# A change to a kernel

A Trainium2 kernel in Tile. Each change is traced through the code before it is run; then its result is given, and at the end why.

## The inputs

The reference program's inputs, by name, type and shape:

~~~text
L0_attn_x: float32 [32, 512, 256]
L0_attn_Wq: float32 [256, 256]
L0_attn_bq: float32 [256]
L0_attn_Wk: float32 [256, 256]
L0_attn_bk: float32 [256]
L0_attn_Wv: float32 [256, 256]
L0_attn_bv: float32 [256]
L0_attn_Wp: float32 [256, 256]
L0_attn_bp: float32 [256]
L0_attn_Wo: float32 [256, 256]
L0_attn_bo: float32 [256]
L0_attn_u: float32 [1, 16, 1, 16]
L0_attn_v: float32 [1, 16, 1, 16]
L0_ffn_gate_w: float32 [256, 8]
L0_ffn_w1: float32 [8, 256, 1024]
L0_ffn_w2: float32 [8, 1024, 256]
~~~

## The kernel

This version passes the check below. Parts that the changes do not touch are left out, as marked.

~~~python
from collections import deque
from contextlib import ExitStack
import numpy as np
import concourse.bass as bass
from concourse import mybir
from concourse._compat import with_exitstack
from concourse.masks import make_identity
F32 = mybir.dt.float32
F32R = mybir.dt.float32r
BF16 = mybir.dt.bfloat16
U32 = mybir.dt.uint32
AF = mybir.ActivationFunctionType
ALU = mybir.AluOpType
AX = mybir.AxisListType
PSUM = bass.MemoryType.PSUM
DRAM = bass.MemoryType.DRAM
P = 128
EPS = 1e-5
BQ, BK, U, V, BP = range(5)
Q_SLOTS = (0, 0, 0, 1, 1, 2)
K_SLOTS = (0, 1, 2, 0, 1, 0)
SLOTS = 6
GELU_A = 0.7978845608028654
GELU_B = 0.044715
@with_exitstack
def attn_moe_kernel(
    ctx: ExitStack,
    tc,
# ... lines 29 to 43 left out
):
    nc = tc.nc
    B, S, D = x.shape
    E, _, FF = w1.shape
    H, HD = 16, 16
    NB = S // P
    DC = D // P
    FC = FF // P
    CAP = 2 * S // E
    RW = D + E
    VW = HD + 1
    assert (S, D, E, CAP, FC) == (512, 256, 8, P, 8) and B % 16 == 0
    const = ctx.enter_context(tc.tile_pool(name="const", bufs=1))
    dram = ctx.enter_context(tc.tile_pool(name="dram", bufs=1, space=DRAM))
    ident = const.tile([P, P], F32, name="ident")
    make_identity(nc, ident)
    cl = const.tile([P, 5, 2], F32, name="cl")
    nc.sync.dma_start(cl, cols)
    bvb = const.tile([P, D], F32, name="bvb")
    nc.sync.dma_start(bvb, bv.partition_broadcast(P))
    bob = const.tile([P, 1, D], F32, name="bob")
    nc.sync.dma_start(bob[:, 0, :], bo.partition_broadcast(P))
    qb = const.tile([P, DC], F32, name="qb")
    nc.vector.tensor_tensor(qb, cl[:, BQ, :], cl[:, U, :], ALU.add)
    nc.vector.tensor_scalar(qb, qb, 0.25, None, ALU.mult)
    idx = [const.tile([P, P], U32, name=f"idx_{k}") for k in range(B // 16)]
    rows = [dram.tile([S, RW], F32, name=f"rows_{b}", tag=f"rows_{b}") for b in range(B)]
    moe = [dram.tile([S, D], F32, name=f"moe_{b}", tag=f"moe_{b}") for b in range(B)]
    park = [dram.tile([S, D], F32, name=f"park_{b}", tag=f"park_{b}") for b in range(B)]
    wts = {
        n: [const.tile([P, DC, D], F32R, name=f"{n}_{h}") for h in ("hi", "lo")]
        for n in ("wq", "wk", "wv", "wo")
    }
    pst = const.tile([SLOTS * HD + 3, H, S], BF16, name="pst")
    qst = [const.tile([SLOTS * HD + 3, 4, S], BF16, name=f"qst_{i}") for i in range(3)]
    kst = [const.tile([SLOTS * HD, 4, S], BF16, name=f"kst_{i}") for i in range(3)]
    for t in qst:
        nc.vector.memset(t[SLOTS * HD :], 1.0)
    zero = const.tile([P, 1, P], F32, name="zero")
    nc.gpsimd.memset(zero, 0.0)
    vts = [const.tile([P, NB, H * VW + 15], F32, name=f"vt_{i}") for i in range(2)]
    for t in vts:
        nc.gpsimd.memset(t, 1.0)
    with ExitStack() as ph:
        sp = ph.enter_context(tc.tile_pool(name="set", bufs=2))
        s1 = ph.enter_context(tc.tile_pool(name="set1", bufs=1))
        ps = ph.enter_context(tc.tile_pool(name="ps_set", bufs=2, space=PSUM))
        def headwise(t):
            return t.rearrange("p k (h c x) -> p k c h x", h=8, c=2)
        for name, src in (("wq", wq), ("wk", wk), ("wv", wv), ("wo", wo)):
            raw = sp.tile([P, DC, D], F32, tag="wraw", name=f"{name}_raw")
            nc.sync.dma_start(raw, src.rearrange("(c p) d -> p c d", p=P))
            if name in ("wq", "wk"):
                srt = sp.tile([P, DC, 2, 8, HD], F32, tag="wsrt", name=f"{name}_srt")
# ... lines 98 to 106 left out
        raw = sp.tile([P, DC, D], F32, tag="wraw", name="wp_raw")
        nc.sync.dma_start(raw, wp.rearrange("(c p) d -> p c d", p=P))
        wps = sp.tile([P, DC, 2, 8, HD], F32, tag="wsrt", name="wp_srt")
        for k in range(DC):
            nc.vector.tensor_copy(wps[:, k], headwise(raw)[:, k])
        sn = s1.tile([P, DC, S], F32, name="sn")
        nc.sync.dma_start(sn, sinu.rearrange("(c p) s -> p c s", p=P))
        hm = s1.tile([P, DC, H], F32, name="hm")
        nc.sync.dma_start(hm, hmask)
        vmu = s1.tile([P, DC], F32, name="vmu")
        nc.vector.tensor_tensor(vmu, cl[:, V, :], cl[:, U, :], ALU.subtract)
        def thirds(src, n, name):
            parts = []
            for i in range(3):
                t = s1.tile([n, S], BF16, name=f"{name}_{i}")
                nc.vector.tensor_copy(t, src)
                if i < 2:
                    nc.vector.tensor_tensor(src, src, t, ALU.subtract)
                parts.append(t)
            return parts
        posT = []
        for c in range(DC):
            pp = ps.tile([P, S], F32, tag="pp", name=f"pp_{c}")
# ... lines 130 to 134 left out
            t = s1.tile([P, S], F32, name=f"posT_{c}")
# ... lines 136 to 138 left out
        pc = ps.tile([P, S], F32, tag="pp", name="pcr")
        for c in range(DC):
            nc.tensor.matmul(pc[:H], hm[:, c, :], posT[c], start=(c == 0), stop=(c == DC - 1))
        cr = s1.tile([H, S], F32, name="cr")
        nc.vector.tensor_copy(cr, pc[:H])
        crd = dram.tile([3, H, S], BF16, name="crd")
# ... lines 145 to 148 left out
        for c in range(DC):
            pd = dram.tile([3, P, S], BF16, name=f"posd_{c}")
# ... lines 151 to 156 left out
    m1 = ctx.enter_context(tc.tile_pool(name="m1", bufs=1))
    m2 = ctx.enter_context(tc.tile_pool(name="m2", bufs=2))
    m3 = ctx.enter_context(tc.tile_pool(name="m3", bufs=3))
    psc = ctx.enter_context(tc.tile_pool(name="sc", bufs=4))
    pet = ctx.enter_context(tc.tile_pool(name="et", bufs=5))
    dsc = ctx.enter_context(tc.tile_pool(name="dsc", bufs=3, space=DRAM))
    ps_s = ctx.enter_context(tc.tile_pool(name="ps_s", bufs=3, space=PSUM))
    ps_t = ctx.enter_context(tc.tile_pool(name="ps_t", bufs=2, space=PSUM))
    ps_h = ctx.enter_context(tc.tile_pool(name="ps_h", bufs=2, space=PSUM))
    ps_a = ctx.enter_context(tc.tile_pool(name="ps_a", bufs=1, space=PSUM))
    G = 2
    def routing():
        with ExitStack() as ph:
            r1 = ph.enter_context(tc.tile_pool(name="rt1", bufs=1))
            r2 = ph.enter_context(tc.tile_pool(name="rt2", bufs=2))
            r3 = ph.enter_context(tc.tile_pool(name="rt3", bufs=3))
            gw = r1.tile([P, DC, E], F32, name="gw")
            nc.sync.dma_start(gw, gate_w.rearrange("(c p) e -> p c e", p=P))
            neghalf = r1.tile([P, G * NB], F32, name="neghalf")
            nc.gpsimd.memset(neghalf, -0.5)
            keys = r1.tile([P, S], F32, name="keys")
            nc.gpsimd.iota(
                keys, [[-1, S]], base=S, channel_multiplier=0, allow_small_or_imprecise_dtypes=True
            )
            prs = [r1.tile([P, NB, 16, E], F32, name=f"pr_{k}") for k in range(B // 16)]
            def route(g):
                xg = r3.tile([P, G, NB, RW], F32, tag="xg", name=f"xg_{g}")
                for b in range(G):
                    nc.sync.dma_start(
                        xg[:, b, :, :D], x[g * G + b].rearrange("(t p) d -> p t d", p=P)
                    )
                st = r2.tile([P, G * NB, 6], F32, tag="st", name=f"st_{g}")
                mv = r2.tile([P, G * NB, 2], F32, tag="mv", name=f"mv_{g}")
                for i in range(G * NB):
                    nc.vector.bn_stats(st[:, i, :], xg[:, i // NB, i % NB, :D])
                    nc.vector.bn_aggr(mv[:, i, :], st[:, i, :])
                    if i % 4 == 3:
                        yield 1600
                var = r2.tile([P, G * NB], F32, tag="var", name=f"var_{g}")
                nc.vector.tensor_scalar(var, mv[:, :, 1], EPS, None, ALU.add)
                rstd = r2.tile([P, G * NB], F32, tag="rstd", name=f"rstd_{g}")
                nc.gpsimd.tensor_tensor(rstd, var, neghalf, ALU.pow)
                yield 400
                logits = ps_a.tile([P, NB, G, E], F32, tag="acc", name=f"lg_{g}")
                for b in range(G):
                    for h in range(2):
                        for t in range(2 * h, 2 * h + 2):
                            i = b * NB + t
                            nc.vector.tensor_scalar(
                                xg[:, b, t, :D], xg[:, b, t, :D], mv[:, i, 0:1],
                                rstd[:, i : i + 1], ALU.subtract, ALU.mult,
                            )
                        pt = ps_h.tile([P, DC, 256], F32, tag="h", name=f"rxT_{g}_{b}_{h}")
                        for dc in range(DC):
                            for t in range(2):
                                nc.tensor.transpose(
                                    pt[:, dc, t * P : (t + 1) * P],
                                    xg[:, b, 2 * h + t, dc * P : (dc + 1) * P], ident,
                                )
                        xnT = r2.tile([P, DC, 256], F32, tag="xnT", name=f"rxnT_{g}_{b}_{h}")
                        nc.scalar.copy(xnT, pt)
                        for t in range(2):
                            for dc in range(DC):
                                nc.tensor.matmul(
                                    logits[:, 2 * h + t, b, :], xnT[:, dc, t * P : (t + 1) * P],
                                    gw[:, dc, :], start=(dc == 0), stop=(dc == DC - 1),
                                )
                        yield 1400
                pr = r2.tile([P, NB * G, E], F32, tag="pr", name=f"prg_{g}")
                lf = r2.tile([P, NB * G, E], F32, tag="lf", name=f"lf_{g}")
                nc.scalar.copy(lf, logits.rearrange("p t b e -> p (t b) e"))
                red = r2.tile([P, NB * G, 1], F32, tag="red", name=f"red_{g}")
                nc.vector.tensor_reduce(red, lf, AX.X, ALU.max)
                nc.vector.tensor_tensor(pr, lf, red.to_broadcast([P, NB * G, E]), ALU.subtract)
                nc.scalar.activation(pr, pr, AF.Exp)
                tot = r2.tile([P, NB * G, 1], F32, tag="tot", name=f"tot_{g}")
                nc.vector.tensor_reduce(tot, pr, AX.X, ALU.add)
                nc.vector.reciprocal(tot, tot)
                k, g0 = divmod(g * G, 16)
                prk = prs[k][:, :, g0 : g0 + G, :]
                nc.vector.tensor_tensor(
                    prk, pr.rearrange("p (t b) e -> p t b e", t=NB),
                    tot.rearrange("p (t b) o -> p t b o", t=NB).to_broadcast([P, NB, G, E]),
                    ALU.mult,
                )
                for b in range(G):
                    nc.vector.tensor_scalar(xg[:, b, :, D:], prk[:, :, b, :], 0.5, None, ALU.mult)
                    nc.sync.dma_start(
                        rows[g * G + b].rearrange("(t p) d -> p t d", p=P), xg[:, b]
                    )
                yield 1600
            def choose(k):
                plane = ps_h.tile([P, NB, P], F32, tag="h", name=f"plane_{k}")
                for t in range(NB):
                    nc.tensor.transpose(
                        plane[:, t, :], prs[k][:, t].rearrange("p b e -> p (b e)"), ident
                    )
                left = r2.tile([P, S], F32, tag="left", name=f"left_{k}")
                nc.vector.tensor_copy(left, plane.rearrange("p t q -> p (t q)"))
                yield 800
                for r in range(CAP // 8):
                    m8 = r2.tile([P, 8], F32, tag="m8", name=f"m8_{k}_{r}")
                    nc.vector.max(m8, left)
                    rest = r2.tile([P, S], F32, tag="left", name=f"left_{k}_{r}")
                    nc.vector.match_replace(rest, m8, left, -1.0)
                    left = rest
                    yield 1200
                key = r2.tile([P, S], F32, tag="left", name=f"key_{k}")
                nc.vector.scalar_tensor_tensor(key, left, 0.0, keys, ALU.is_lt, ALU.mult)
                top = r1.tile([P, P], F32, tag="top", name=f"top_{k}")
                for r in range(CAP // 8):
                    m8 = top[:, r * 8 : r * 8 + 8]
                    nc.vector.max(m8, key)
                    if r + 1 < CAP // 8:
                        rest = r2.tile([P, S], F32, tag="left", name=f"key_{k}_{r}")
                        nc.vector.match_replace(rest, m8, key, -1.0)
                        key = rest
                    yield 1200
                nc.vector.tensor_scalar(top, top, -1.0, float(S), ALU.mult, ALU.add)
                pt = ps_h.tile([P, P], F32, tag="h", name=f"ptop_{k}")
                nc.tensor.transpose(pt, top, ident)
                nc.vector.tensor_copy(idx[k], pt)
                yield 400
            for g in range(B // G):
                yield from route(g)
                if g == 0:
                    yield None
                if (g + 1) * G % 16 == 0:
                    yield from choose(g * G // 16)
    def halves(src, name, pool=None):
        pool = pool or m1
        hi = pool.tile([P, 2, 256], F32R, tag="hi", name=f"{name}_hi")
        nc.scalar.copy(hi, src)
        lo = pool.tile([P, 2, 256], F32R, tag="lo", name=f"{name}_lo")
        nc.vector.tensor_tensor(lo, src, hi.bitcast(F32), ALU.subtract)
        return hi, lo
    def product(dst, pairs, first=True, last=True):
        n = len(pairs)
        for i, ((lh, ll), (rh, rl)) in enumerate(pairs):
            nc.tensor.matmul(dst, lh, rh, start=first and i == 0, stop=False)
            nc.tensor.matmul(dst, lh, rl, start=False, stop=False)
            nc.tensor.matmul(dst, ll, rh, start=False, stop=last and i == n - 1)
    PASS = 330
    parts = {}
    def project(b):
        qp = m1.tile([P, 3, 2, S], BF16, tag="qp", name=f"qp_{b}")
        kp = m1.tile([P, 3, 2, S], BF16, tag="kp", name=f"kp_{b}")
        vt = vts[b % 2]
        parts[b] = (qp, kp)
        src = rows[b].rearrange("(t p) d -> p t d", p=P)
        for h in range(2):
            xr = m3.tile([P, 2, RW], F32, tag="xr", name=f"pxr_{b}_{h}")
            nc.gpsimd.dma_start(xr, src[:, 2 * h : 2 * h + 2])
            yield 0
            px = ps_h.tile([P, 2, 256], F32, tag="h", name=f"pxT_{b}_{h}")
            for dc in range(DC):
                for t in range(2):
                    nc.tensor.transpose(
                        px[:, dc, t * P : (t + 1) * P], xr[:, t, dc * P : (dc + 1) * P], ident
                    )
            xh, xl = halves(px, f"px_{b}_{h}")
            yield 440
            cs = slice(h * 256, h * 256 + 256)
            for name, dst, bias in (("wq", qp, qb), ("wk", kp, cl[:, BK, :])):
                wh, wl = wts[name]
                pq = ps_h.tile([P, 2, 256], F32, tag="h", name=f"p{name}_{b}_{h}")
                for c in range(2):
                    fs = slice(c * P, (c + 1) * P)
                    product(
                        pq[:, c, :],
                        [((wh[:, dc, fs], wl[:, dc, fs]), (xh[:, dc, :], xl[:, dc, :]))
                         for dc in range(DC)],
                    )
                r = m1.tile([P, 2, 256], F32, tag="res", name=f"r{name}_{b}_{h}")
                for c in range(2):
                    nc.scalar.activation(
                        dst[:, 0, c, cs], pq[:, c, :], AF.Identity, bias=bias[:, c : c + 1]
                    )
                    nc.vector.scalar_tensor_tensor(
                        r[:, c, :], pq[:, c, :], bias[:, c : c + 1], dst[:, 0, c, cs],
                        ALU.add, ALU.subtract,
                    )
                nc.scalar.copy(dst[:, 1, :, cs], r)
                nc.vector.tensor_tensor(dst[:, 2, :, cs], r, dst[:, 1, :, cs], ALU.subtract)
                yield 4 * PASS
            wh, wl = wts["wv"]
            pv = ps_h.tile([P, 2, 256], F32, tag="h", name=f"pv_{b}_{h}")
            for t in range(2):
                ts = slice(t * P, (t + 1) * P)
                product(
                    pv[:, t, :],
                    [((xh[:, dc, ts], xl[:, dc, ts]), (wh[:, dc, :], wl[:, dc, :]))
                     for dc in range(DC)],
                )
            for t in range(2):
                nc.vector.tensor_tensor(
                    vt[:, 2 * h + t, : H * VW].rearrange("p (h d) -> p h d", d=VW)[:, :, :HD],
                    pv[:, t, :].rearrange("p (h d) -> p h d", d=HD),
                    bvb.rearrange("p (h d) -> p h d", d=HD), ALU.add,
                )
            yield 4 * PASS
    def stack(u):
        b, w = divmod(u, 4)
        for dst, src, slots in ((qst[u % 3], parts[b][0], Q_SLOTS), (kst[u % 3], parts[b][1], K_SLOTS)):
            dv = dst.rearrange("p (i c) s -> p i c s", c=2)
            for i in range(2):
                r0 = (2 * w + i) * HD
                for sl in range(SLOTS):
                    nc.sync.dma_start(
                        dv[sl * HD : (sl + 1) * HD, i], src[r0 : r0 + HD, slots[sl]]
                    )
    attn = {}
    parked, summed = set(), set()
    def merge(u, pav):
        b, w = divmod(u, 4)
        if w == 0:
            attn[b] = m1.tile([P, NB, D], F32, tag="attn", name=f"attn_{b}")
        pt = ps_h.tile([P, NB, 4, 32], F32, tag="h", name=f"pavT_{u}")
        for t in range(NB):
            nc.tensor.transpose(
                pt[:, t].rearrange("p j d -> p (j d)"), pav[:, t * P : (t + 1) * P], ident
            )
        rs = m2.tile([P, NB, 4, 1], F32, tag="rs", name=f"rs_{u}")
        nc.vector.reciprocal(rs, pt[:, :, :, HD : HD + 1])
        nc.vector.tensor_tensor(
            attn[b][:, :, 64 * w : 64 * w + 64].rearrange("p t (j d) -> p t j d", d=HD),
# ... lines 383 to 387 left out
    def finish(b):
        at = attn.pop(b)
        wh, wl = wts["wo"]
        for h in range(2):
            sl = slice(2 * h * P, (2 * h + 2) * P)
            xb = m2.tile([P, 2, D], F32, tag="xb", name=f"xb_{b}_{h}")
            nc.gpsimd.dma_start(xb, x[b, sl].rearrange("(t p) d -> p t d", p=P))
            nc.gpsimd.tensor_tensor(xb, xb, bob.to_broadcast([P, 2, D]), ALU.add)
            pa = ps_h.tile([P, 2, 256], F32, tag="h", name=f"paT_{b}_{h}")
            for c in range(2):
                for t in range(2):
                    nc.tensor.transpose(
                        pa[:, c, t * P : (t + 1) * P], at[:, 2 * h + t, c * P : (c + 1) * P], ident
                    )
            ah, al = halves(pa, f"pa_{b}_{h}")
            yield 440
            po = ps_h.tile([P, 2, 256], F32, tag="h", name=f"po_{b}_{h}")
            for t in range(2):
                ts = slice(t * P, (t + 1) * P)
                product(
                    po[:, t, :],
                    [((ah[:, c, ts], al[:, c, ts]), (wh[:, c, :], wl[:, c, :])) for c in range(2)],
                )
            nc.vector.tensor_tensor(xb, po, xb, ALU.add)
            nc.gpsimd.dma_start(park[b][sl].rearrange("(t p) d -> p t d", p=P), xb)
            yield 4 * PASS
        parked.add(b)
        if b in summed:
            yield from final(b)
    def final(b):
        for t in range(NB):
            if t % 2 == 0:
                sl = slice(t * P, (t + 2) * P)
                xb = m2.tile([P, 2, D], F32, tag="xb", name=f"xf_{b}_{t}")
                nc.gpsimd.dma_start(xb, park[b][sl].rearrange("(t p) d -> p t d", p=P))
            mo = lent[0].tile([P, D], F32, tag="wraw", name=f"mo_{b}_{t}")
            nc.gpsimd.dma_start(mo, moe[b][t * P : (t + 1) * P])
            mb = m2.tile([P, D], BF16, tag="y", name=f"mb_{b}_{t}")
            nc.vector.tensor_copy(mb, mo)
            nc.vector.tensor_tensor(xb[:, t % 2, :], xb[:, t % 2, :], mb, ALU.add)
            if t % 2 == 1:
                nc.sync.dma_start(out[b, sl].rearrange("(t p) d -> p t d", p=P), xb)
            yield 0
    lent = []
    def experts():
        w2p = ctx.enter_context(tc.tile_pool(name="w2p", bufs=2))
        lent.append(w2p)
        g3 = ctx.enter_context(tc.tile_pool(name="g3", bufs=3))
        pwt = ctx.enter_context(tc.tile_pool(name="wt", bufs=FC))
        jobs = [(e, p) for e in range(E) for p in range(B // 2)]
        wtile = {}
        def load(e, f):
            hi = pwt.tile([P, 2, 256], F32R, tag="whi", name=f"whi_{e}_{f}")
            lo = pwt.tile([P, 2, 256], F32R, tag="wlo", name=f"wlo_{e}_{f}")
            for k in range(2):
                raw = w2p.tile([P, 256], F32, tag="wraw", name=f"wraw_{e}_{f}_{k}")
                if k == 0:
                    nc.sync.dma_start(
                        raw.rearrange("p (c q) -> p c q", c=DC),
                        w1[e].rearrange("(c p) f -> p c f", p=P)[:, :, f * P : (f + 1) * P],
                    )
                else:
                    nc.sync.dma_start(raw, w2[e, f * P : (f + 1) * P, :])
                nc.scalar.copy(hi[:, k, :], raw)
                nc.vector.tensor_tensor(lo[:, k, :], raw, hi[:, k, :].bitcast(F32), ALU.subtract)
            wtile[e, f] = (hi, lo)
        def gather(e, p):
            if e == 0:
                for b in (2 * p, 2 * p + 1):
                    tc.keep_in_program_order(
                        nc.gpsimd.dma_start(
                            moe[b].rearrange("(p t) (k d) -> p (t k) d", p=P, d=P),
                            zero.to_broadcast([P, NB * DC, P]),
                        )
                    )
            xr = m3.tile([P, 2, RW], F32, tag="xr", name=f"xg_{e}_{p}")
            for i in range(2):
                b = 2 * p + i
                r = b % 16 * E + e
                nc.gpsimd.indirect_dma_start(
                    out=xr[:, i, :], out_offset=None, in_=rows[b][:, :],
                    in_offset=bass.IndirectOffsetOnAxis(ap=idx[b // 16][:, r : r + 1], axis=0),
                )
            return xr
        def transposed(e, p, xr):
            px = ps_h.tile([P, 2, 256], F32, tag="h", name=f"xT_{e}_{p}")
            for dc in range(DC):
                for i in range(2):
                    nc.tensor.transpose(
                        px[:, dc, i * P : (i + 1) * P], xr[:, i, dc * P : (dc + 1) * P], ident
                    )
            return halves(px, f"x_{e}_{p}", m2)
        def hidden(e, p, fp, xh, xl):
            ph = ps_h.tile([P, 2, 256], F32, tag="h", name=f"h_{e}_{p}_{fp}")
            for k in range(2):
                wh, wl = wtile[e, 2 * fp + k]
                product(
                    ph[:, k, :],
                    [((wh[:, 0, dc * P : (dc + 1) * P], wl[:, 0, dc * P : (dc + 1) * P]),
                      (xh[:, dc, :], xl[:, dc, :])) for dc in range(DC)],
                )
            s = m2.tile([P, 2, 256], F32, tag="gs", name=f"gs_{e}_{p}_{fp}")
            nc.scalar.activation(s, ph, AF.Square)
            nc.vector.scalar_tensor_tensor(s, s, 1.0 / GELU_B, ph, ALU.add, ALU.mult)
            nc.scalar.activation(s, s, AF.Tanh, scale=GELU_A * GELU_B)
            nc.vector.scalar_tensor_tensor(s, s, 1.0, ph, ALU.add, ALU.mult)
            gh = g3.tile([P, 2, 256], F32R, tag="gh", name=f"gh_{e}_{p}_{fp}")
            nc.scalar.copy(gh, s)
            gl = g3.tile([P, 2, 256], F32R, tag="gl", name=f"gl_{e}_{p}_{fp}")
            nc.gpsimd.tensor_tensor(gl, s, gh.bitcast(F32), ALU.subtract)
            return gh, gl
        def back(e, p, fp, acc, g):
            gh, gl = g
            for k in range(2):
                wh, wl = wtile[e, 2 * fp + k]
                for i in range(2):
                    ts = slice(i * P, (i + 1) * P)
                    product(
                        acc[:, i, :], [((gh[:, k, ts], gl[:, k, ts]), (wh[:, 1, :], wl[:, 1, :]))],
                        first=(fp == 0 and k == 0 and i == 0), last=(fp == FC // 2 - 1 and k == 1 and i == 1),
                    )
        for f in range(FC):
            load(0, f)
        NF = FC // 2
        LAG = 2
        rows_of, xs, accs, gs = {0: gather(0, 0)}, {}, {}, {}
        xs[0] = transposed(0, 0, rows_of[0])
        yield 440
        for i in range(len(jobs) * NF + LAG):
            n, fp = divmod(i, NF)
            if n < len(jobs):
                e, p = jobs[n]
                if fp == 0 and n + 1 < len(jobs):
                    rows_of[n + 1] = gather(*jobs[n + 1])
                gs[i] = hidden(e, p, fp, *xs[n])
                yield 4 * PASS
                if fp == 2 and n + 1 < len(jobs):
                    xs[n + 1] = transposed(*jobs[n + 1], rows_of[n + 1])
                    yield 440
                if fp == NF - 1:
                    del xs[n]
            if i < LAG:
# ... lines 530 to 532 left out
            if fp == 0:
                accs[n] = ps_a.tile([P, 2, 256], F32, tag="acc", name=f"acc_{e}_{p}")
# ... lines 535 to 538 left out
            if fp == NF - 1:
                acc, xr = accs.pop(n), rows_of.pop(n)
                for k in range(2):
                    b = 2 * p + k
                    r = b % 16 * E + e
                    y = m2.tile([P, D], F32, tag="y", name=f"y_{e}_{b}")
# ... lines 545 to 553 left out
            if fp == NF - 1 and e == E - 1:
                for b in (2 * p, 2 * p + 1):
                    summed.add(b)
                    if b in parked:
                        yield from final(b)
    routed = []
    def background():
        yield from router
        routed.append(True)
        yield from experts()
    first_queue = deque()
    router = routing()
    second = background()
    credit = 0.0
    def fill(ns, drain=False):
        nonlocal credit
        credit += ns
# ... lines 571 to 582 left out
    NU = 4 * B
    NS = NU * NB
    FILL, FILL_R = 920.0, 3000.0
    raws, stgs, scs, ets, pavs = {}, {}, {}, {}, {}
    def head_of(u, j):
        return 4 * (u % 4) + j
    def positions(s):
        n, j = divmod(s, 4)
        u, rb = divmod(n, NB)
        if (rb, j) == (0, 0):
            raws[u] = dsc.tile([4, S, S + 1], F32, tag="raw", name=f"raw_{u}")
        if j % 2 == 0:
            stgs[0] = m2.tile([P, 2, S + 1], F32, tag="stg", name=f"stg_{n}_{j}")
            nc.gpsimd.memset(stgs[0][:, :, 0:1], 0.0)
        stg = stgs[0]
        pp = ps_s.tile([P, S], F32, tag="s", name=f"pp_{n}_{j}")
# ... lines 599 to 607 left out
    def fetch(pair):
        n, p = divmod(pair, 2)
        u, rb = divmod(n, NB)
        shifted = raws[u].rearrange("j r s -> j (r s)")[:, S:].rearrange("j (r s) -> r j s", s=S)
        sc = psc.tile([P, 2, S], F32, tag="sc", name=f"sc_{n}_{p}")
        nc.sync.dma_start(sc, shifted[rb * P : (rb + 1) * P, 2 * p : 2 * p + 2])
        scs[pair] = sc
    def scores(s):
        n, j = divmod(s, 4)
        u, rb = divmod(n, NB)
        sc = scs[s // 2][:, j % 2, :]
        pc = ps_s.tile([P, S], F32, tag="s", name=f"pc_{n}_{j}")
        nc.tensor.matmul(
            pc, qst[u % 3][: SLOTS * HD, j, rb * P : (rb + 1) * P], kst[u % 3][:, j, :],
            start=True, stop=True,
        )
        mx = m3.tile([P, 1], F32, tag="mx", name=f"mx_{n}_{j}")
        nc.vector.tensor_tensor_reduce(sc, pc, sc, 1.0, -3.0e38, ALU.add, ALU.max, mx)
        nc.vector.tensor_scalar(sc, sc, mx, None, ALU.subtract)
    def exponents(s):
        n, j = divmod(s, 4)
        half = n % 2
        sc = scs[s // 2][:, j % 2, :]
        if half == 0:
            ets[j] = pet.tile([P, NB, 256], F32, tag="et", name=f"et_{n}_{j}")
        pt = ps_t.tile([P, NB, P], F32, tag="t", name=f"pt_{n}_{j}")
# ... lines 634 to 639 left out
    def weigh(n, et):
        u, rb = divmod(n, NB)
        vt = vts[u // 4 % 2]
        pav = ps_h.tile([P, 256], F32, tag="h", name=f"pav_{n}")
        for t in range(NB):
            for j in range(4):
                h0 = head_of(u, j) * VW
                nc.tensor.matmul(
# ... lines 648 to 650 left out
        if rb == 1:
            pavs[0] = m1.tile([P, S], F32, tag="pav", name=f"pavs_{n}")
        nc.vector.tensor_copy(pavs[0][:, (rb // 2) * 256 : (rb // 2) * 256 + 256], pav)
        if rb == NB - 1:
            first_queue.append(merge(u, pavs[0]))
    while next(router) is not None:
        pass
    for _ in project(0):
        pass
    stack(0)
    LEAD = 16
# ... lines 662 to 685 left out
    for _ in second:
        pass
    fill(0, drain=True)
def _sinusoids(seq: int, dim: int) -> np.ndarray:
    pos = np.arange(seq, dtype=np.float32)
    idx = np.arange(dim // 2, dtype=np.float32)
    inv_freq = np.float32(1.0) / np.float32(10000.0) ** (np.float32(2.0) * idx / np.float32(dim))
    ang = pos[:, None] * inv_freq[None, :]
    return np.ascontiguousarray(np.concatenate([np.sin(ang), np.cos(ang)], axis=-1).T)
def kernel(**inputs):
# ... lines 696 to 712 left out
    args = [
        nc.dram_tensor(k, v.shape, mybir.dt.from_np(v.dtype), kind="ExternalInput").ap()
        for k, v in arrays.items()
    ]
    out = nc.dram_tensor("out_0", a["x"].shape, F32, kind="ExternalOutput").ap()
# ... lines 718 to 722 left out
~~~

## The check

Each version is built for the chip and then run in the instruction-level simulator with its race detector on. The run must end, and the outputs must be finite and agree with the reference within bounds. A version can fail by a data race, a semaphore race, a deadlock, NaN or inf, wrong values, a read of memory that it has not written, or a refusal by the build. The simulator fills memory that was never written with NaN and refuses most reads of bytes that still belong to an earlier tile. Tile gives a tile its slot at its first write; tiles of one tag take their slots in the order in which the code first writes them, while other ready work may be reordered; a deadlock over slots is found when the kernel is built. The race detector takes semaphore waits and drains, with what follows from them, as order. Queue order serves between TensorE's matmuls and transposes, except in the row-tile case below; on another engine it does not order a compute instruction's write after an earlier compute instruction's read, whatever the distance. It also counts as data races, when nothing orders them, two engines on one PSUM bank and 32-partition quadrant, reads included; two matmuls from different row tiles of one tiling mode into one bank and quadrant; and two Pool instructions in which different Q7 cores both read or both write the same 16 partitions, the cores being counted from each operand's start partition. A wait on an engine's compute instruction covers its earlier compute instructions. Most reads of SBUF or PSUM bytes last written under another tensor's name are refused, padding included.

## Change 1, to the kernel above

~~~diff
--- before.py
+++ after.py
@@ -52,7 +52,7 @@
     CAP = 2 * S // E
     RW = D + E
     VW = HD + 1
-    assert (S, D, E, CAP, FC) == (512, 256, 8, P, 8) and B % 16 == 0
+    assert (S, D, E, CAP, FC) == (512, 256, 8, P, 8) and B == 32
     const = ctx.enter_context(tc.tile_pool(name="const", bufs=1))
     dram = ctx.enter_context(tc.tile_pool(name="dram", bufs=1, space=DRAM))
     ident = const.tile([P, P], F32, name="ident")
@@ -164,125 +164,126 @@
     ps_t = ctx.enter_context(tc.tile_pool(name="ps_t", bufs=2, space=PSUM))
     ps_h = ctx.enter_context(tc.tile_pool(name="ps_h", bufs=2, space=PSUM))
     ps_a = ctx.enter_context(tc.tile_pool(name="ps_a", bufs=1, space=PSUM))
-    G = 2
+    rt = ExitStack()
+    r0 = rt.enter_context(tc.tile_pool(name="rt0", bufs=1))
+    rl = rt.enter_context(tc.tile_pool(name="rtl", bufs=2))
+    rf = ExitStack()
+    rp = rf.enter_context(tc.tile_pool(name="rtp", bufs=1))
+    prs = [(rp, r0)[k].tile([P, NB, 16, E], F32, name=f"pr_{k}") for k in range(2)]
     def routing():
         with ExitStack() as ph:
             r1 = ph.enter_context(tc.tile_pool(name="rt1", bufs=1))
             r2 = ph.enter_context(tc.tile_pool(name="rt2", bufs=2))
-            r3 = ph.enter_context(tc.tile_pool(name="rt3", bufs=3))
-            gw = r1.tile([P, DC, E], F32, name="gw")
-            nc.sync.dma_start(gw, gate_w.rearrange("(c p) e -> p c e", p=P))
-            neghalf = r1.tile([P, G * NB], F32, name="neghalf")
-            nc.gpsimd.memset(neghalf, -0.5)
-            keys = r1.tile([P, S], F32, name="keys")
-            nc.gpsimd.iota(
-                keys, [[-1, S]], base=S, channel_multiplier=0, allow_small_or_imprecise_dtypes=True
-            )
-            prs = [r1.tile([P, NB, 16, E], F32, name=f"pr_{k}") for k in range(B // 16)]
+            r4 = ph.enter_context(tc.tile_pool(name="rt4", bufs=4))
+            gw = r1.tile([P, DC, 32], F32, name="gw")
+            nc.vector.memset(gw, 0.0)
+            nc.sync.dma_start(gw[:, :, :E], gate_w.rearrange("(c p) e -> p c e", p=P))
+            def normalize(b):
+                xg = r4.tile([P, NB, D], F32, tag="xg", name=f"xg_{b}")
+                nc.sync.dma_start(xg, x[b].rearrange("(t p) d -> p t d", p=P))
+                st = r2.tile([P, NB, 6], F32, tag="st", name=f"st_{b}")
+                mv = r2.tile([P, NB, 2], F32, tag="mv", name=f"mv_{b}")
+                for t in range(NB):
+                    nc.vector.bn_stats(st[:, t, :], xg[:, t, :])
+                for t in range(NB):
+                    nc.vector.bn_aggr(mv[:, t, :], st[:, t, :])
+                rstd = r2.tile([P, NB, 1], F32, tag="rstd", name=f"rstd_{b}")
+                nc.vector.tensor_scalar(rstd, mv[:, :, 1:2], EPS, -0.5, ALU.add, ALU.pow)
+                yield 1600
+                for t in range(NB):
+                    nc.vector.tensor_scalar(
+                        xg[:, t, :], xg[:, t, :], mv[:, t, 0:1], rstd[:, t, :],
+                        ALU.subtract, ALU.mult,
+                    )
+                nc.sync.dma_start(rows[b][:, :D].rearrange("(t p) d -> p t d", p=P), xg)
+                yield 1000
+                return xg
             def route(g):
-                xg = r3.tile([P, G, NB, RW], F32, tag="xg", name=f"xg_{g}")
-                for b in range(G):
-                    nc.sync.dma_start(
-                        xg[:, b, :, :D], x[g * G + b].rearrange("(t p) d -> p t d", p=P)
-                    )
-                st = r2.tile([P, G * NB, 6], F32, tag="st", name=f"st_{g}")
-                mv = r2.tile([P, G * NB, 2], F32, tag="mv", name=f"mv_{g}")
-                for i in range(G * NB):
-                    nc.vector.bn_stats(st[:, i, :], xg[:, i // NB, i % NB, :D])
-                    nc.vector.bn_aggr(mv[:, i, :], st[:, i, :])
-                    if i % 4 == 3:
-                        yield 1600
-                var = r2.tile([P, G * NB], F32, tag="var", name=f"var_{g}")
-                nc.vector.tensor_scalar(var, mv[:, :, 1], EPS, None, ALU.add)
-                rstd = r2.tile([P, G * NB], F32, tag="rstd", name=f"rstd_{g}")
-                nc.gpsimd.tensor_tensor(rstd, var, neghalf, ALU.pow)
-                yield 400
-                logits = ps_a.tile([P, NB, G, E], F32, tag="acc", name=f"lg_{g}")
-                for b in range(G):
+                lg = ps_a.tile([P, S], F32, tag="acc", name=f"lg_{g}")
+                for j in range(4):
+                    xg = yield from normalize(4 * g + j)
                     for h in range(2):
-                        for t in range(2 * h, 2 * h + 2):
-                            i = b * NB + t
-                            nc.vector.tensor_scalar(
-                                xg[:, b, t, :D], xg[:, b, t, :D], mv[:, i, 0:1],
-                                rstd[:, i : i + 1], ALU.subtract, ALU.mult,
-                            )
-                        pt = ps_h.tile([P, DC, 256], F32, tag="h", name=f"rxT_{g}_{b}_{h}")
+                        pt = ps_h.tile([P, DC, 256], F32, tag="h", name=f"rxT_{g}_{j}_{h}")
                         for dc in range(DC):
                             for t in range(2):
                                 nc.tensor.transpose(
                                     pt[:, dc, t * P : (t + 1) * P],
-                                    xg[:, b, 2 * h + t, dc * P : (dc + 1) * P], ident,
+                                    xg[:, 2 * h + t, dc * P : (dc + 1) * P], ident,
                                 )
-                        xnT = r2.tile([P, DC, 256], F32, tag="xnT", name=f"rxnT_{g}_{b}_{h}")
+                        xnT = r2.tile([P, DC, 256], F32, tag="xnT", name=f"rxnT_{g}_{j}_{h}")
                         nc.scalar.copy(xnT, pt)
-                        for t in range(2):
-                            for dc in range(DC):
-                                nc.tensor.matmul(
-                                    logits[:, 2 * h + t, b, :], xnT[:, dc, t * P : (t + 1) * P],
-                                    gw[:, dc, :], start=(dc == 0), stop=(dc == DC - 1),
-                                )
-                        yield 1400
-                pr = r2.tile([P, NB * G, E], F32, tag="pr", name=f"prg_{g}")
-                lf = r2.tile([P, NB * G, E], F32, tag="lf", name=f"lf_{g}")
-                nc.scalar.copy(lf, logits.rearrange("p t b e -> p (t b) e"))
-                red = r2.tile([P, NB * G, 1], F32, tag="red", name=f"red_{g}")
-                nc.vector.tensor_reduce(red, lf, AX.X, ALU.max)
-                nc.vector.tensor_tensor(pr, lf, red.to_broadcast([P, NB * G, E]), ALU.subtract)
-                nc.scalar.activation(pr, pr, AF.Exp)
-                tot = r2.tile([P, NB * G, 1], F32, tag="tot", name=f"tot_{g}")
-                nc.vector.tensor_reduce(tot, pr, AX.X, ALU.add)
-                nc.vector.reciprocal(tot, tot)
-                k, g0 = divmod(g * G, 16)
-                prk = prs[k][:, :, g0 : g0 + G, :]
-                nc.vector.tensor_tensor(
-                    prk, pr.rearrange("p (t b) e -> p t b e", t=NB),
-                    tot.rearrange("p (t b) o -> p t b o", t=NB).to_broadcast([P, NB, G, E]),
-                    ALU.mult,
-                )
-                for b in range(G):
-                    nc.vector.tensor_scalar(xg[:, b, :, D:], prk[:, :, b, :], 0.5, None, ALU.mult)
-                    nc.sync.dma_start(
-                        rows[g * G + b].rearrange("(t p) d -> p t d", p=P), xg[:, b]
-                    )
-                yield 1600
-            def choose(k):
-                plane = ps_h.tile([P, NB, P], F32, tag="h", name=f"plane_{k}")
+                        for dc in range(DC):
+                            nc.tensor.matmul(
+                                lg[32 * j : 32 * j + 32, h * 256 : h * 256 + 256],
+                                gw[:, dc, :], xnT[:, dc, :], start=(dc == 0), stop=(dc == DC - 1),
+                            )
+                        yield 700
+                    if g == 0 and j == 0:
+                        yield None
+                ls = r2.tile([P, S], F32, tag="ls", name=f"ls_{g}")
+                nc.scalar.copy(ls, lg)
+                lt = ps_h.tile([P, NB, 4, 32], F32, tag="h", name=f"lt_{g}")
                 for t in range(NB):
                     nc.tensor.transpose(
-                        plane[:, t, :], prs[k][:, t].rearrange("p b e -> p (b e)"), ident
-                    )
-                left = r2.tile([P, S], F32, tag="left", name=f"left_{k}")
-                nc.vector.tensor_copy(left, plane.rearrange("p t q -> p (t q)"))
-                yield 800
-                for r in range(CAP // 8):
-                    m8 = r2.tile([P, 8], F32, tag="m8", name=f"m8_{k}_{r}")
-                    nc.vector.max(m8, left)
-                    rest = r2.tile([P, S], F32, tag="left", name=f"left_{k}_{r}")
-                    nc.vector.match_replace(rest, m8, left, -1.0)
-                    left = rest
-                    yield 1200
-                key = r2.tile([P, S], F32, tag="left", name=f"key_{k}")
-                nc.vector.scalar_tensor_tensor(key, left, 0.0, keys, ALU.is_lt, ALU.mult)
-                top = r1.tile([P, P], F32, tag="top", name=f"top_{k}")
-                for r in range(CAP // 8):
-                    m8 = top[:, r * 8 : r * 8 + 8]
-                    nc.vector.max(m8, key)
-                    if r + 1 < CAP // 8:
-                        rest = r2.tile([P, S], F32, tag="left", name=f"key_{k}_{r}")
-                        nc.vector.match_replace(rest, m8, key, -1.0)
-                        key = rest
-                    yield 1200
-                nc.vector.tensor_scalar(top, top, -1.0, float(S), ALU.mult, ALU.add)
-                pt = ps_h.tile([P, P], F32, tag="h", name=f"ptop_{k}")
-                nc.tensor.transpose(pt, top, ident)
-                nc.vector.tensor_copy(idx[k], pt)
-                yield 400
-            for g in range(B // G):
+                        lt[:, t].rearrange("p j e -> p (j e)"), ls[:, t * P : (t + 1) * P], ident
+                    )
+                yield 440
+                pr = r2.tile([P, NB, 4, E], F32, tag="pr", name=f"prg_{g}")
+                red = r2.tile([P, NB, 4, 1], F32, tag="red", name=f"red_{g}")
+                nc.vector.tensor_reduce(red, lt[:, :, :, :E], AX.X, ALU.max)
+                nc.vector.tensor_tensor(
+                    pr, lt[:, :, :, :E], red.to_broadcast([P, NB, 4, E]), ALU.subtract
+                )
+                nc.scalar.activation(pr, pr, AF.Exp)
+                nc.vector.tensor_reduce(red, pr, AX.X, ALU.add)
+                nc.vector.reciprocal(red, red)
+                k, g0 = divmod(4 * g, 16)
+                prk = prs[k][:, :, g0 : g0 + 4, :]
+                nc.vector.tensor_tensor(prk, pr, red.to_broadcast([P, NB, 4, E]), ALU.mult)
+                half = r2.tile([P, 4, NB, E], F32, tag="half", name=f"half_{g}")
+                nc.vector.tensor_scalar(half, prk.rearrange("p t b e -> p b t e"), 0.5, None, ALU.mult)
+                for j in range(4):
+                    nc.sync.dma_start(
+                        rows[4 * g + j][:, D:].rearrange("(t p) e -> p t e", p=P), half[:, j]
+                    )
+                yield 1600
+            for g in range(B // 4):
                 yield from route(g)
-                if g == 0:
-                    yield None
-                if (g + 1) * G % 16 == 0:
-                    yield from choose(g * G // 16)
+    def choose(k):
+        plane = ps_h.tile([P, NB, P], F32, tag="h", name=f"plane_{k}")
+        for t in range(NB):
+            nc.tensor.transpose(
+                plane[:, t, :], prs[k][:, t].rearrange("p b e -> p (b e)"), ident
+            )
+        left = rl.tile([P, S], F32, tag="left", name=f"left_{k}")
+        nc.vector.tensor_copy(left, plane.rearrange("p t q -> p (t q)"))
+        yield 800
+        for r in range(CAP // 8):
+            m8 = rl.tile([P, 8], F32, tag="m8", name=f"m8_{k}_{r}")
+            nc.vector.max(m8, left)
+            rest = rl.tile([P, S], F32, tag="left", name=f"left_{k}_{r}")
+            nc.vector.match_replace(rest, m8, left, -1.0)
+            left = rest
+            yield 1200
+        key = rl.tile([P, S], F32, tag="left", name=f"key_{k}")
+        nc.gpsimd.iota(
+            key, [[-1, S]], base=S, channel_multiplier=0, allow_small_or_imprecise_dtypes=True
+        )
+        nc.vector.scalar_tensor_tensor(key, left, 0.0, key, ALU.is_lt, ALU.mult)
+        top = r0.tile([P, P], F32, tag="top", name=f"top_{k}")
+        for r in range(CAP // 8):
+            m8 = top[:, r * 8 : r * 8 + 8]
+            nc.vector.max(m8, key)
+            if r + 1 < CAP // 8:
+                rest = rl.tile([P, S], F32, tag="left", name=f"key_{k}_{r}")
+                nc.vector.match_replace(rest, m8, key, -1.0)
+                key = rest
+            yield 1200
+        nc.vector.tensor_scalar(top, top, -1.0, float(S), ALU.mult, ALU.add)
+        pt = ps_h.tile([P, P], F32, tag="h", name=f"ptop_{k}")
+        nc.tensor.transpose(pt, top, ident)
+        nc.vector.tensor_copy(idx[k], pt)
+        yield 400
     def halves(src, name, pool=None):
         pool = pool or m1
         hi = pool.tile([P, 2, 256], F32R, tag="hi", name=f"{name}_hi")
@@ -430,10 +431,15 @@
             yield 0
     lent = []
     def experts():
-        w2p = ctx.enter_context(tc.tile_pool(name="w2p", bufs=2))
+        w2p = ctx.enter_context(tc.tile_pool(name="w2p", bufs=2, side="right"))
+        pwt = ctx.enter_context(tc.tile_pool(name="wt", bufs=FC, side="right"))
         lent.append(w2p)
-        g3 = ctx.enter_context(tc.tile_pool(name="g3", bufs=3))
-        pwt = ctx.enter_context(tc.tile_pool(name="wt", bufs=FC))
+        first = ExitStack()
+        pools = {
+            "g": first.enter_context(tc.tile_pool(name="g2", bufs=2)),
+            "x": first.enter_context(tc.tile_pool(name="x1", bufs=1)),
+        }
+        chooser = choose(1)
         jobs = [(e, p) for e in range(E) for p in range(B // 2)]
         wtile = {}
         def load(e, f):
@@ -476,7 +482,7 @@
                     nc.tensor.transpose(
                         px[:, dc, i * P : (i + 1) * P], xr[:, i, dc * P : (dc + 1) * P], ident
                     )
-            return halves(px, f"x_{e}_{p}", m2)
+            return halves(px, f"x_{e}_{p}", pools["x"])
         def hidden(e, p, fp, xh, xl):
             ph = ps_h.tile([P, 2, 256], F32, tag="h", name=f"h_{e}_{p}_{fp}")
             for k in range(2):
@@ -491,9 +497,9 @@
             nc.vector.scalar_tensor_tensor(s, s, 1.0 / GELU_B, ph, ALU.add, ALU.mult)
             nc.scalar.activation(s, s, AF.Tanh, scale=GELU_A * GELU_B)
             nc.vector.scalar_tensor_tensor(s, s, 1.0, ph, ALU.add, ALU.mult)
-            gh = g3.tile([P, 2, 256], F32R, tag="gh", name=f"gh_{e}_{p}_{fp}")
+            gh = pools["g"].tile([P, 2, 256], F32R, tag="gh", name=f"gh_{e}_{p}_{fp}")
             nc.scalar.copy(gh, s)
-            gl = g3.tile([P, 2, 256], F32R, tag="gl", name=f"gl_{e}_{p}_{fp}")
+            gl = pools["g"].tile([P, 2, 256], F32R, tag="gl", name=f"gl_{e}_{p}_{fp}")
             nc.gpsimd.tensor_tensor(gl, s, gh.bitcast(F32), ALU.subtract)
             return gh, gl
         def back(e, p, fp, acc, g):
@@ -510,11 +516,22 @@
             load(0, f)
         NF = FC // 2
         LAG = 2
+        SWITCH = NF * (B // 4 - 1)
         rows_of, xs, accs, gs = {0: gather(0, 0)}, {}, {}, {}
         xs[0] = transposed(0, 0, rows_of[0])
         yield 440
         for i in range(len(jobs) * NF + LAG):
             n, fp = divmod(i, NF)
+            if i == SWITCH:
+                for _ in chooser:
+                    pass
+                first.close()
+                rt.close()
+                pools["g"] = ctx.enter_context(tc.tile_pool(name="g3", bufs=3, reuse_waits="tile"))
+                pools["x"] = ctx.enter_context(tc.tile_pool(name="x2", bufs=2, reuse_waits="tile"))
+            elif i < SWITCH:
+                for _ in range(3):
+                    next(chooser, None)
             if n < len(jobs):
                 e, p = jobs[n]
                 if fp == 0 and n + 1 < len(jobs):
@@ -559,6 +576,8 @@
     routed = []
     def background():
         yield from router
+        yield from choose(0)
+        rf.close()
         routed.append(True)
         yield from experts()
     first_queue = deque()
~~~

### Trace

1. The diff, hunk by hunk.
- Assert: `B == 32`.
- Pools: `rt0`, `rtl` (stack `rt`) and `rtp` (stack `rf`) open outside `routing`. `prs[0]` is in `rtp`, `prs[1]` in `rt0`.
- `normalize(b)`: `xg` is [P,4,256] in `rt4`. `rstd` comes from a VectorE `tensor_scalar` with `ALU.pow`. Only `rows[b][:, :D]` is stored.
- `route(g)`: four batches per group. `lg` is [P,512], tag `acc`, written per quadrant. `rows[b][:, D:]` is stored at the end. `yield None` moves to g=0, j=0.
- `choose(k)`: top level, tags `left` and `m8` in `rtl`, iota directly into `key`.
- `experts`: `w2p` and `wt` on the right side, temporary pools `g2` (2 slots) and `x1` (1 slot).
- `transposed` and `hidden` allocate from `pools[...]`.
- Loop: `SWITCH` closes `first` and `rt`, then opens `g3` and `x2`.
- `background`: `choose(0)`, then `rf.close()`.

2. New operands in `normalize`. Shapes agree: `mv[:, :, 1:2]` and `rstd` are both [P,4,1], and both pointer scalars are fp32 [P,1].
The line `nc.vector.tensor_scalar(rstd, mv[:, :, 1:2], EPS, -0.5, ALU.add, ALU.pow)` replaces `nc.gpsimd.tensor_tensor(rstd, var, neghalf, ALU.pow)`. Is a power legal on VectorE? The Trainium skill, "Trainium Architecture — The Big Picture", lists VectorE for add, multiply, copy, cast and compare, and names transcendentals such as exp and sqrt as what it is not for. An inverse square root is such a function. The old code kept a separate `neghalf` tile to run this operation on GpSimd. No other printed line puts `pow` on VectorE. This is a candidate for refusal at instruction encoding, and nothing printed clears it.

3. `lg` accumulation. The tile is 512 fp32, one bank. For j=0, h=0, dc=0 has start and clears the bits of quadrant 0, and dc=1 adds. For h=1, the start clears the bits of that quadrant again, but the h=0 group has ended and its data stays. j=1, 2, 3 use partitions 32, 64, 96, which are independent quadrants with the same row tile. `gw` is zeroed over all 32 columns before the DMA into `:E`, so M=32 and all 128×512 elements are written before `nc.scalar.copy(ls, lg)`. The sums are correct.

4. Softmax layout. `lt[:, t]` is tokens × (j, e32), and only `:E` is read. `red` is reused for max and then sum, which Tile orders. For g=0, k=0 and g0=0. For g=5, k=1 and g0=4. For g=7, k=1 and g0=12. All 16 batch columns of both `prs` are covered. Each VectorE instruction has at most one PSUM input. `half[:, j]` is [P,4,8] and matches the destination.

5. Who writes `rows[0]` before its first read? The driver runs `while next(router) is not None`, then all of `project(0)`. The router now stops at `if g == 0 and j == 0: yield None`. At that point only `rows[0][:, :D]` has been stored. `project` is unchanged: `xr` is [P,2,RW], and `nc.gpsimd.dma_start(xr, src[:, 2 * h : 2 * h + 2])` reads all 264 columns. Columns 256 to 263 are written by the `half[:, j]` DMA at the end of `route(0)`, which is traced later and therefore ordered after this read. In the old code the whole `xg[:, b]` row was stored before `yield None`. So the DMA reads 32 unwritten bytes per row on every schedule. The transposes use only `xr[:, t, :256]`, so the NaN fill does not reach an output, but the read itself is of unwritten memory. When `project(1)` and later calls are traced depends on `fill` and the main loop, which are left out.

6. `choose` slots. Tag `left` has 2 slots. After the 16th `match_replace`, one slot holds `left` and the other is free for `key`. The iota writes `key`, the in-place `scalar_tensor_tensor` reads both tiles, and `left` is then released. Two slots suffice. The generator has 1+16+16+1 = 34 yields, and at three per trip it ends by i=11. The first use of `idx[1]` is `gather(0, 8)` (b=16) at i=28, n=7, fp=0, after the drain. The names `r0` in `stack` and `rl` in `product` are locals there and shadow nothing that matters.

7. Deadlock over `g2` and `x1`?
- `g2`: `gh` of trip i needs the slot of trip i−2, released by `back(i−2)`. That call is traced later but does not depend on trip i, so it can move ahead.
- `x1`: `xs[n+1]` is written at fp=2, while `xs[n]` is read again at fp=3. Its `px` holds one of the two `h` slots until then. The foreground `h` tiles shown are each drained without a second slot, and `ph` of fp=3 then takes the free slot and releases `xs[n]`.
No cycle appears in the printed lines, though parts of `weigh` and `merge` are left out.

8. The switch. `SWITCH = 4 * (8 - 1) = 28`. Which tiles of `first` are live at i=28?
- `xs[7]` was made at i=26 (n=6, fp=2) from `x1`, and `hidden(e, p, fp, *xs[n])` reads it at i=28, 29, 30 and 31.
- With `LAG = 2`, `gs[26]` and `gs[27]` from `g2` are still owed to `back` at i=28 and 29 (the call lies in left-out lines).
`first.close()` runs at the top of i=28, before these reads are traced. `g3` and `x2` then open on the left side, where `rtl`, `rt0`, `g2` and `x1` were freed. Matmuls thus name tiles of a closed pool while new tiles (`gh` of trip 28, `xs[8]` at i=30) are placed in the freed space. Either the trace is refused for touching a tile of a closed pool, or the reads risk bytes now written under another name.

9. Pool order and space. The left side opens `rt0`, `rtl`, `rtp` and the routing pools, and closes them in reverse order, with `g2` and `x1` closed before `rt`. For the expert phase in KiB per partition, the old total is 2+12+32 plus 8 for `hi`/`lo` in `m2`, which is 54. The new total before the switch is 2+32+8+4+2.5+4.1, about 52.6, and after it 2+32+12+8 = 54. Routing drops `xg` from 24.75 to 16 and adds 4 for `ls`. Space does not grow.

10. Weighing. Two faults would act while the kernel is built, before any simulation: reads traced against tiles of the closed pools `x1` and `g2` (step 8), and `pow` placed on VectorE (step 2). Neither refusal is proven by a printed line, but either one would come first. If the build accepts both, the read of `rows[0][:, D:]` in `project(0)` (step 5) occurs on every schedule early in the run and points to an unwritten-memory failure. A pass needs all three to be tolerated, which is unlikely. The forecast is a refusal by the build, with the unwritten read as the runner-up.

Verdict before the run: the build refuses it (chance of passing: 8 in 100).

### Result

The version deadlocked.

~~~text
DeadlockException: Deadlock detected!
Tile wraw_1_1_0_12090 (needed by I-12091, InstDMACopy from kernel.py::451) is waiting for a slot of tag 'wraw' of pool 'w2p' (bufs=2); all of that tag's slots are held by wraw_1_0_0_12080, wraw_1_0_1_12084.
Tile whi_1_0_12078 (needed by I-12082, InstTensorCopy from kernel.py::457) is waiting for a slot of tag 'whi' of pool 'wt' (bufs=8); all of that tag's slots are held by whi_0_0_3268, whi_0_1_3278, whi_0_2_3288, whi_0_3_3298, whi_0_4_3308, whi_0_5_3318, whi_0_6_3328, whi_0_7_3338.
Tile xb_2_0_8629 (needed by I-8630, InstDMACopy from kernel.py::395) is waiting for a slot of tag 'xb' of pool 'm2' (bufs=2); all of that tag's slots are held by xb_1_0_6420, xb_1_1_6482.
Tile x_0_3_hi_4618 (needed by I-4619, InstTensorCopy from kernel.py::290) is waiting for a slot of tag 'hi' of pool 'x1' (bufs=1); all of that tag's slots are held by x_0_2_hi_4023.
Tile xg_0_5_5592 (needed by I-5595, InstDMACopy from kernel.py::473) is waiting for a slot of tag 'xr' of pool 'm3' (bufs=3); all of that tag's slots are held by xg_0_2_3749, xg_0_3_4352, xg_0_4_5136.
Tile pv_2_1_4986 (needed by I-4987, InstMatmult from kernel.py::297) is waiting for a slot of tag 'h' of pool 'ps_h' (bufs=2); all of that tag's slots are held by pav_21_4967, xT_0_3_4613.
Tile pavs_21_4984 (needed by I-4985, InstTensorCopy from kernel.py::672) is waiting for a slot of tag 'pav' of pool 'm1' (bufs=1); all of that tag's slots are held by pavs_17_4415.
Tile et_24_1_5283 (needed by I-5289, InstActivation from kernel.py::655) is waiting for a slot of tag 'et' of pool 'et' (bufs=5); all of that tag's slots are held by et_22_0_4955, et_22_1_5006, et_22_2_5024, et_22_3_5076, et_24_0_5239.
Tile pt_24_3_5363 (needed by I-5364, InstMatmult from kernel.py::654) is waiting for a slot of tag 't' of pool 'ps_t' (bufs=2); all of that tag's slots are held by pt_24_1_5284, pt_24_2_5324.
[cut]
~~~

## Trying a fix

`x_0_3_hi` waits for the one `x1` slot, held by `x_0_2_hi`, so `xT_0_3` keeps one of two `h` slots. `x_0_2` is last read by `hidden` at `fp == 3`, traced after `transposed` at `fp == 2`; its `ph` likely stands behind `pv_2_1`. `pav_21` holds the other `h` slot until `pavs_21` replaces `pavs_17`, whose merge likely also stands behind `pv_2_1`. Step 7 missed this chain. `bufs=1` for `x1` set it off. A repair must trace that last read before the next transposes, through n=7, since `x2` reuses `x1`'s bytes. A second `x1` slot costs 4 KiB: about 56.6 against 54 by step 9's counts. Step 5's unwritten read would remain, so `project` should fetch `:D` only.

~~~diff
--- before.py
+++ after.py
@@ -308,5 +308,5 @@
         for h in range(2):
             xr = m3.tile([P, 2, RW], F32, tag="xr", name=f"pxr_{b}_{h}")
-            nc.gpsimd.dma_start(xr, src[:, 2 * h : 2 * h + 2])
+            nc.gpsimd.dma_start(xr[:, :, :D], src[:, 2 * h : 2 * h + 2, :D])
             yield 0
             px = ps_h.tile([P, 2, 256], F32, tag="h", name=f"pxT_{b}_{h}")
@@ -539,5 +539,5 @@
                 gs[i] = hidden(e, p, fp, *xs[n])
                 yield 4 * PASS
-                if fp == 2 and n + 1 < len(jobs):
+                if fp == (2 if i >= SWITCH + NF else NF - 1) and n + 1 < len(jobs):
                     xs[n + 1] = transposed(*jobs[n + 1], rows_of[n + 1])
                     yield 440
~~~

Through n=7 every `xT` now waits only for matmuls traced before it, so its `h` slot always comes free. From n=8 `x2` has two slots. No space is added, and the early `yield None` stays. Left open are the reads of `xs[7]` after `first.close()`, the left-out order that puts `project(1)` after the store of `rows[1]`, and `pow` on VectorE. The build traced past the switch, which favours a pass. Chance of passing: 66 in 100.

The patched version was refused by the build.

~~~text
DOES NOT COMPILE: (TensorScalarPtr: I-373)Source Kernel "kernel:"File "kernel.py",line 191 [INTERNAL_ERROR] [NCC_IXCG864] ISA check failed
 6# 0x000055C49E95A59B in bin/walrus_driver
[cut]
~~~

### A second try, on top of the first

The deadlock is gone: the patched version now reaches code generation, where the fault suspected in step 2 shows. The ISA check refuses I-373, a `TensorScalarPtr` from line 191. Counting from the hunk that starts at line 164, that is `nc.vector.tensor_scalar(rstd, mv[:, :, 1:2], EPS, -0.5, ALU.add, ALU.pow)`. Its operands agree in shape, and the passing kernel adds `EPS` in such an instruction, so the new operation, `ALU.pow` on VectorE, is the likely reason. The passing kernel ran the power on GpSimd, as a `tensor_tensor` against a tile of -0.5. A repair must keep the add on VectorE, and here the power goes back to GpSimd, with a [P, NB, 1] `neghalf` tile. No other printed line puts `pow` on VectorE.

~~~diff
--- before.py
+++ after.py
@@ -179,4 +179,6 @@
             nc.vector.memset(gw, 0.0)
             nc.sync.dma_start(gw[:, :, :E], gate_w.rearrange("(c p) e -> p c e", p=P))
+            neghalf = r1.tile([P, NB, 1], F32, name="neghalf")
+            nc.gpsimd.memset(neghalf, -0.5)
             def normalize(b):
                 xg = r4.tile([P, NB, D], F32, tag="xg", name=f"xg_{b}")
@@ -189,5 +191,6 @@
                     nc.vector.bn_aggr(mv[:, t, :], st[:, t, :])
                 rstd = r2.tile([P, NB, 1], F32, tag="rstd", name=f"rstd_{b}")
-                nc.vector.tensor_scalar(rstd, mv[:, :, 1:2], EPS, -0.5, ALU.add, ALU.pow)
+                nc.vector.tensor_scalar(rstd, mv[:, :, 1:2], EPS, None, ALU.add)
+                nc.gpsimd.tensor_tensor(rstd, rstd, neghalf, ALU.pow)
                 yield 1600
                 for t in range(NB):
~~~

Both instructions now have forms that the passing kernel used, and Tile orders the add, the in-place power and the normalization. `neghalf` holds 16 bytes of data per partition, in the routing phase, which step 9 counts as smaller than before. The extra GpSimd step can shift the schedule, though no slot wait changes. Still unproven are the reads of `xs[7]` after `first.close()` and the left-out order of `project(1)`. Chance of passing: 77 in 100.

The patched version passed the check.

The pass confirms both mends and the left-out order that the tries guessed at. Repeating the add without `ALU.pow` isolates the refused part. "A repair must keep the add on VectorE" claims too much. The first try's "A repair must trace that last read before the next transposes" also claims too much: the version before the change passed with the transposes at `fp == 2` and two slots for `hi` and `lo`. Neither the delay at n=7 nor the narrowed `project` read was tested alone. The patch, not run on a chip, cures both reported faults, giving up the transposes' place before `fp == 3` through n=7, which is four trips past `SWITCH`, and the VectorE power.

## Why change 1 failed

The check's rule decides the deadlock: tiles of one tag are first written in the order of the code, so a stuck `h` tile holds back later ones that would free it. Before the change, `hi` and `lo` had two slots in `m2`, so draining `px` waited only for reads traced before it. The second rule comes from the runs: the build refuses `ALU.pow` in this VectorE `tensor_scalar`, while GpSimd's `tensor_tensor` form passes.

On a chip. The build stops while the instructions are being ordered, so no program exists and nothing reaches a chip.

The trace in hindsight. Step 7 closed with "The foreground `h` tiles shown are each drained without a second slot". That was false, and so was the claim that `ph` of fp=3 "then takes the free slot and releases `xs[n]`". The printed `weigh` copies `pav` into the one-slot `pavs`, and `merge`, merely queued by `first_queue.append`, takes `pt` with tag `h` before it frees the previous `pavs`. Its "No cycle appears in the printed lines" was therefore false, and step 10 left a deadlock out of what a pass needs.

Step 8's suspicion was false as a cause: the patched version keeps `first.close()` and `rt.close()` at `SWITCH`, still reads `xs[7]` afterwards, and passes.

Step 2 suspected a real second fault. Step 10's "either one would come first" was false: the slot deadlock came first, and the refusal of `pow` showed only once it was gone. The read in step 5 was never reached in a simulation, because the first try narrowed it before any version built. The counts (`SWITCH` 28, 34 yields) hold.

To carry over. When a change leaves a tag so few slots that a tile is written before the last traced read of the tile whose slot it takes, count the PSUM tile feeding that write as held until that read. Then check whether that read, or the release of another holder of that PSUM tag, itself needs a further slot of the tag.
